# A change to a kernel

A Trainium2 kernel in raw Bass. Each change is traced through the code before it is run; then its result is given, and at the end why.

## The reference

~~~python
import numpy as np
import jax
import jax.numpy as jnp
def _softmax(x, axis=-1):
    return jax.nn.softmax(x, axis=axis)
def _gelu(x):
    return jax.nn.gelu(x, approximate=True)
def _silu(x):
    return jax.nn.silu(x)
def _sigmoid(x):
    return jax.nn.sigmoid(x)
def _layernorm(x, axis=-1, eps=1e-05):
    m = jnp.mean(x, axis=axis, keepdims=True)
    v = jnp.var(x, axis=axis, keepdims=True)
    return (x - m) / jnp.sqrt(v + eps)
def _scatter_add(tgt, idx, src, axis=0):
    return tgt.at[idx].add(src)
def _segment_sum(src, seg, n):
    return jax.ops.segment_sum(src, seg, n)
kernel_name = 'mk_adj_preln_d1_adj_r2_48ab88'
def setup_inputs(seed: int=0):
    np.random.seed(seed)
    _w = jnp.asarray
    def _rec_inputs():
        import jax
        import jax.numpy as jnp
        _gk = jax.random.key(seed)
        x = -0.0005207 + 1.001 * jax.random.normal(jax.random.fold_in(_gk, 1), (8192, 128), jnp.float32)
        _w = (1.0 + jnp.arange(8192, dtype=jnp.float32)) ** (-0.5)
        _w = _w / _w.mean()
        _pij = jnp.clip(0.00195312 * _w[:, None] * _w[None, :], 0.0, 1.0)
        _a = jax.random.uniform(jax.random.fold_in(_gk, 2), (8192, 8192)) < _pij
        adj = _a.astype(jnp.int32)
        return (x, adj)
    x, adj = _rec_inputs()
    def _L0_gnn_setup():
        import jax, jax.numpy as jnp
        import numpy as np
        ALPHA = 0.2
        NEG_INF = -9000000000000000.0
        key = jax.random.key(seed)
        k1, k2, k3, k4 = jax.random.split(key, 4)
        N, F_in, F_out = (4096, 128, 128)
        x = jax.random.normal(k1, (N, F_in), dtype=jnp.float32)
        adj = jax.random.randint(k2, (N, N), 0, 2, dtype=jnp.int32)
        W = jax.random.normal(k3, (F_in, F_out), dtype=jnp.float32) * (1.0 / np.sqrt(F_in))
        a = jax.random.normal(k4, (2 * F_out, 1), dtype=jnp.float32) * 0.05
        return {'x': x, 'adj': adj, 'W': W, 'a': a}
    _L0_gnn_all = _L0_gnn_setup()
    _L0_gnn_in = {k: v for k, v in _L0_gnn_all.items() if k in ('W', 'a')}
    del _L0_gnn_all
    return {'x': x, 'adj': adj, 'L0_gnn_W': _L0_gnn_in['W'], 'L0_gnn_a': _L0_gnn_in['a']}
def reference(x, adj, L0_gnn_W, L0_gnn_a):
    import jax
    import jax.numpy as jnp
    def _L0_gnn_ref(x, adj, W, a):
        import jax, jax.numpy as jnp
        import numpy as np
        ALPHA = 0.2
        NEG_INF = -9000000000000000.0
        h = x @ W
        F_out = h.shape[1]
        a1 = a[:F_out, 0]
        a2 = a[F_out:, 0]
        s1 = h @ a1
        s2 = h @ a2
        e = jax.nn.leaky_relu(s1[:, None] + s2[None, :], negative_slope=ALPHA)
        scores = jnp.where(adj > 0, e, NEG_INF)
        attention = jax.nn.softmax(scores, axis=1)
        h_prime = attention @ h
        return jax.nn.elu(h_prime)
    h = jnp.maximum(_layernorm(x, axis=-1), 0.0)
    x = x + _L0_gnn_ref(h, adj, L0_gnn_W, L0_gnn_a)
    return x
_drawn_inputs = setup_inputs
def setup_inputs(seed=0):
    import zlib
    import numpy as np
    out = dict(_drawn_inputs(seed))
    spreads = {}
    factors = {}
    for name, (base, spread) in spreads.items():
        noise = np.random.default_rng([zlib.crc32(name.encode()), seed]).standard_normal(out[name].shape)
        drawn = base * np.exp(spread * noise) if base else spread * noise
        out[name] = jnp.asarray(drawn.astype(out[name].dtype))
    for name, factor in factors.items():
        out[name] = (out[name] * factor).astype(out[name].dtype)
    return out
~~~

## The kernel

This version passes the check below. Parts that the changes do not touch are left out, as marked.

~~~python
import concourse.bass as bass
from concourse import mybir
from contextlib import ExitStack
dt = mybir.dt
ALU = mybir.AluOpType
ACT = mybir.ActivationFunctionType
AX = mybir.AxisListType
RMAX = bass.bass_isa.ReduceOp.max
ALPHA = 0.2
EPS = 1e-5
PLUS, MINUS = 0x20, 0x10
NOEDGE = PLUS | MINUS
PLUS4, MINUS4 = PLUS * 0x01010101, MINUS * 0x01010101
MINUS_RESCALE = 4.0
FP16_TOP = 32768.0
def build(nc, x, adj, W, a, out):
    N, F = x.shape
    P = 128
    NB = N // P
    NQ = 4
    QC = N // NQ
    NH = 2
    CC = QC // NH
    NS = 4
    NT = CC // 128
    NK = 4
    NJ = NH * NT * NK
    NI = NB // 2
    CH = 2 * NH
    R = F + 1
    CW = CC // 4
    G = NJ // NK
    XP = 4
    GP = G // XP
# ... lines 35 to 40 left out
    with ctx:
        def sb(name, shape, d):
            return ctx.enter_context(nc.sbuf_tensor(name, shape, d))
        def bank(name):
            return ctx.enter_context(nc.psum_tensor(name, [P, 512], f32))
        def sem(name):
            return ctx.enter_context(nc.semaphore(name))
# ... lines 48 to 81 left out
        hn = sb("hn", [P, 4, NQ, F], f32)
# ... lines 83 to 86 left out
        x_sb = uv_flat[:, 0:2 * NB * F].bitcast(f32).rearrange("p (m g f) -> p m g f", g=NQ, f=F)
# ... lines 88 to 94 left out
        UVR = len(uv32)
# ... lines 96 to 99 left out
        ln = early[:, NQ * P:NQ * P + 8 * NB].rearrange("p (i b) -> p i b", b=NB)
# ... lines 101 to 114 left out
        mean_ps = acc_minus[1][:, 0:F]
        x_landed = [sem(f"x_landed{i}") for i in range(XP)]
        w_landed = sem("w_landed")
        adj_landed = [sem(f"adj_landed{q}") for q in range(CH)]
        ident_ready = sem("ident_ready")
        ones_ready = sem("ones_ready")
        weights_step = sem("weights_step")
        pe_weights = sem("pe_weights")
        bound_root = sem("bound_root")
        stats_step = sem("stats_step")
        var_ready = sem("var_ready")
        root_ready = sem("root_ready")
        hn_act = sem("hn_act")
        centred = sem("centred")
        hn_pool = sem("hn_pool")
        turned = sem("turned")
        evac_dve = sem("evac_dve")
        evac_act = sem("evac_act")
        s1_mm = sem("s1_mm")
        s1_transposed = sem("s1_transposed")
        s1_spread_mm = sem("s1_spread_mm")
        s1bias_ready = sem("s1bias_ready")
        s1col_ready = sem("s1col_ready")
# ... lines 138 to 145 left out
        mean_mm = sem("mean_mm")
        rstd_ready = sem("rstd_ready")
        s2_maxima = sem("s2_maxima")
        s2_turned_parts = sem("s2_turned_parts")
# ... lines 150 to 164 left out
        plus_scaled = sem("plus_scaled")
        both_added = sem("both_added")
        sums_ready = sem("sums_ready")
        finish_step = sem("finish_step")
        elu_exp = sem("elu_exp")
        xres_landed = sem("xres_landed")
        result_ready = sem("result_ready")
        result_stored = sem("result_stored")
        FINISH_STEPS = 10
        LOW_DVE = (0, 2, 4, 6)
        S_ACT = 1
        S_DVE = NS - S_ACT
        block = ctx.enter_context(nc.Block())
        def parity(n, q):
            return q % 2 if isinstance(n, int) and n == 0 else q // NH
        def half(n, q):
            return q // 2 if isinstance(n, int) and n == 0 else q % NH
        def load_adj(eng, n, q, quarters):
            for g in quarters:
                eng.dma_start(raw_slot[q][32 * g:32 * g + 32, :, :],
                              adj_view[g, half(n, q), :, 2 * n + parity(n, q), :, :]).then_inc(adj_landed[q], 16)
        def load_x(eng, i, quarters):
            for g in quarters:
                eng.dma_start(x_sb[:, GP * i:GP * (i + 1), g, :], x_quarters[g, :, GP * i:GP * (i + 1), :])\
                    .then_inc(x_landed[i], 16)
        def by_set(group):
            return group.rearrange("f (k g b) -> f k g b", k=NK, g=NQ)
        def by_node(bank_):
            return bank_[:, :].rearrange("f (g b k) -> f k g b", g=NQ, k=NK)
        def by_quarter(row, i):
            return row.rearrange("p (g t) -> p g t", g=NQ)[:, :, NK * XP * i:NK * XP * (i + 1)]
        def lows_dve(gr):
            return len([g for g in LOW_DVE if g <= gr])
        def lows_pool(gr):
            return 2 * (gr + 1) - lows_dve(gr)
        def low_part(eng, gr, w):
            lo = uv[:, NK * gr:NK * gr + NK, 2 * R * w + R:2 * R * w + R + F]
            hi = uv[:, NK * gr:NK * gr + NK, 2 * R * w:2 * R * w + F]
            return eng.tensor_tensor(lo, uv32[gr % UVR][w], hi, ALU.subtract)
        @block.sync
        def _(sp):
            sp.dma_start(w_sb[:, :], W).then_inc(w_landed, 16)
            for i in range(2):
                sp.dma_start(a_sb[:, i:i + 1], a[i * F:(i + 1) * F, :]).then_inc(w_landed, 16)
            for i in range(XP):
                load_x(sp, i, range(NQ))
            for q in range(CH):
                load_adj(sp, 0, q, range(NQ))
            def load_iteration(n):
                for q in range(CH):
                    sp.wait_ge(noedge_dve, CH * n + q - CH + 1)
                    sp.wait_ge(noedge_act, CH * n + q - CH + 1)
                    load_adj(sp, n, q, (0, 1))
# ... lines 218 to 234 left out
        def _(pool):
            pool.memset(ident[:, :], 0.0).then_inc(ident_ready, 1)
            pool.wait_ge(ident_ready, 1)
            pool.affine_select(out=ident[:, :], in_=ident[:, :], compare_op=ALU.not_equal, fill=1.0,
                               base=0, pattern=[[-1, P]], channel_multiplier=1).then_inc(ident_ready, 1)
            pool.wait_ge(ident_ready, 2)
            for g in range(NQ):
                for q in range(NQ):
                    pool.tensor_copy(sel[:, g, q, :], ident[:, 32 * g:32 * g + 32]).then_inc(ident_ready, 1)
            for i in range(XP):
                gr = GP * i + GP - 1
                part = slice(NQ * gr, NQ * gr + NQ)
                def along(row):
                    return ln[:, row, part].rearrange("p (g o) -> p g o", o=1).to_broadcast([P, NQ, F])
                pool.wait_ge(rstd_ready, i + 1)
                if i:
                    pool.wait_ge(turned, gr - 3)
                pool.tensor_tensor(hn[:, gr % 4, :, :], x_sb[:, gr, :, :], along(0), ALU.subtract)\
                    .then_inc(centred, 1)
                pool.wait_ge(centred, i + 1)
                pool.tensor_tensor(hn[:, gr % 4, :, :], hn[:, gr % 4, :, :], along(7), ALU.mult)\
                    .then_inc(hn_pool, 1)
            pool.wait_ge(s2_step, 1)
            pool.partition_all_reduce(small[:, 1:2], small[:, 0:1], P, RMAX).then_inc(s2max_ready, 1)
            for gr in range(G):
                for w in range(1 if gr in LOW_DVE else 2):
                    pool.wait_ge(high_ready, 2 * gr + w + 1)
                    low_part(pool, gr, w).then_inc(low_pool, 1)
        @block.scalar
        def _(act):
            def edge_bytes(n, q, load=None, first=False):
                c = CH * n + q
                slot = q % 2
                if load is not None:
                    act.wait_ge(noedge_dve, c - 1)
                    act.wait_ge(noedge_act, c - 1)
                    load_adj(act, *load, (2, 3))
                act.wait_ge(adj_landed[q], 64 * n + 64)
                if not first:
                    act.wait_ge(code_turned, c - 1)
                act.activation(noedge[:, slot, S_DVE * CC:].bitcast(dt.int8),
                               raw_slot[q][:, S_DVE:, :].rearrange("p s c -> p (s c)"),
                               ACT.Sign, scale=2.0, bias=small[:, 7:8]).then_inc(noedge_act, 1)
            def signs(n, q, groups):
                h, slot = half(n, q), q % 2
                for s in groups:
                    act.activation(code[:, slot, s * CC:(s + 1) * CC], s2row[:, h * CC:(h + 1) * CC],
                                   ACT.Sign, bias=s1bias_at(n, q, s)).then_inc(signs_ready, 1)
            def chunk(n, q, load=None):
                edge_bytes(n, q, load)
                signs(n, q, range(NS))
            def s1bias_at(n, q, s):
                b = 2 * n + parity(n, q)
                return s1bias[:, bass.ds(b, 1), s:s + 1].rearrange("p b s -> p (b s)")
            def scale_plus(pair, par):
                first = isinstance(pair, int) and pair == 0
                act.wait_ge(chunk_summed, CH * pair + (3 + par if first else NH * par + NH))
                act.wait_ge(pair_factors, pair + 1)
                act.activation(scaled_plus[:, par, :], acc_plus[par][:, 0:2 * R], ACT.Copy,
                               scale=a_now[:, par:par + 1]).then_inc(plus_scaled, 1)
            def fetch_factors(pair):
                act.activation(a_now[:, :], a_plus[:, bass.ds(2 * pair, 2)], ACT.Copy)\
                    .then_inc(pair_factors, 1)
            def elu_exponential(pair):
                act.wait_ge(finish_step, FINISH_STEPS * pair + 8)
                act.activation(yexp[:, :, :], ymin[:, :, :], ACT.Exp).then_inc(elu_exp, 1)
            def root(i):
                part = slice(i * NB // XP, (i + 1) * NB // XP)
                act.wait_ge(var_ready, i + 1)
                act.activation(ln[:, 2, part], ln[:, 1, part], ACT.Sqrt).then_inc(root_ready, 1)
            def normalise(gr):
                act.wait_ge(rstd_ready, gr // GP + 1)
                if gr >= 4:
                    act.wait_ge(turned, gr - 3)
                for g in range(NQ):
                    b = NQ * gr + g
                    ins = act.activation(hn[:, gr % 4, g, :], x_sb[:, gr, g, :], ACT.Identity,
                                         scale=ln[:, 7, b:b + 1], bias=ln[:, 3, b:b + 1])
                ins.then_inc(hn_act, 1)
            def evacuate(gr):
                act.wait_ge(turned, gr + 1)
                act.activation(by_set(hn_t[gr]), by_node(work[gr % 4]), ACT.Relu,
                               accum_out=colsum[:, gr:gr + 1]).then_inc(evac_act, 1)
            def s2_rows(i):
                act.wait_ge(s2_mm, i + 1)
                act.activation(s2row[:, 512 * i:512 * (i + 1)].rearrange("p (m b k) -> p m k b", k=NK, b=32),
                               s2_ps[i % 2][:, :].rearrange("p (m k b) -> p m k b", k=NK, b=32),
                               ACT.Copy).then_inc(s2_copied, 1)
            root(0)
            for gr in range(G):
                if gr % GP != GP - 1:
                    normalise(gr)
                if gr % GP == 1 and gr // GP + 1 < XP:
                    root(gr // GP + 1)
                if gr == 3:
                    act.wait_ge(weights_step, 4)
                    act.activation(small[:, 3:4], small[:, 2:3], ACT.Sqrt, scale=float(F)).then_inc(bound_root, 1)
                if gr >= 2 and gr % 2:
                    evacuate(gr - 2)
                if gr in (9, 13):
                    s2_rows(gr // 4 - 2)
            act.wait_ge(minus_one, 1)
            act.activation(small[:, 12:13], small[:, 7:8], ACT.Exp)
            edge_bytes(0, 0, first=True)
            edge_bytes(0, 1, first=True)
            evacuate(G - 1)
            s2_rows(2)
            s2_rows(3)
            act.wait_ge(s1bias_ready, 1)
            signs(0, 0, (0, 1))
            def high_parts(gr):
                for w in range(2):
                    act.wait_ge(uv32_ready, 2 * gr + w + 1)
                    act.activation(uv[:, NK * gr:NK * gr + NK, 2 * R * w:2 * R * w + F],
                                   uv32[gr % UVR][w], ACT.Copy).then_inc(high_ready, 1)
            act.wait_ge(s2_turned_parts, XP)
            act.wait_ge(s2_step, 3)
            act.activation(bexp[:, 0, :], s2_turned[:, :, 0], ACT.Exp, bias=small[:, 4:5]).then_inc(bexp_ready, 1)
# ... lines 353 to 363 left out
            high_parts(4)
            edge_bytes(0, 2, load=(1, 0))
            high_parts(5)
            signs(0, 2, (0,))
# ... lines 368 to 400 left out
            def iteration(n, last=False):
                chunk(n, 0, load=(n, 2))
                fetch_factors(n - 1)
                scale_plus(n - 1, 0)
                chunk(n, 1, load=(n, 3))
                chunk(n, 2, load=None if last else (n + 1, 0))
                scale_plus(n - 1, 1)
                chunk(n, 3, load=None if last else (n + 1, 1))
                elu_exponential(n - 1)
            with act.Fori(2, NI - 1) as n:
                iteration(n)
            iteration(NI - 1, last=True)
            act.wait_ge(plus_scaled, NB - 2)
            fetch_factors(NI - 1)
# ... lines 415 to 418 left out
        def _(dve):
            dve.memset(ones[:, :], 1.0).then_inc(ones_ready, 1)
            dve.memset(small[:, 7:8], -1.0).then_inc(minus_one, 1)
            step = [0]
            def after(ins):
                step[0] += 1
                ins.then_inc(stats_step, 1)
                dve.wait_ge(stats_step, step[0])
            def variances(i):
                part = slice(i * NB // XP, (i + 1) * NB // XP)
                dve.wait_ge(x_landed[i], 16 * NQ)
                for b in range(i * NB // XP, (i + 1) * NB // XP):
                    ins = dve.bn_stats(stats[:, b, :], x_sb[:, b // NQ, b % NQ, :])
                after(ins)
                mean_e, m2_e = stats[:, part, 1], stats[:, part, 2]
                mean_o, m2_o = stats[:, part, 4], stats[:, part, 5]
                dve.tensor_tensor(ln[:, 3, part], mean_e, mean_o, ALU.add)
                dve.tensor_tensor(ln[:, 4, part], mean_e, mean_o, ALU.subtract)
                after(dve.tensor_tensor(ln[:, 5, part], m2_e, m2_o, ALU.add))
                dve.tensor_scalar(ln[:, 0, part], ln[:, 3, part], 0.5, None, ALU.mult)
                dve.tensor_scalar(ln[:, 5, part], ln[:, 5, part], 1.0 / F, EPS, ALU.mult, ALU.add)
                after(dve.tensor_tensor(ln[:, 6, part], ln[:, 4, part], ln[:, 4, part], ALU.mult))
                dve.scalar_tensor_tensor(ln[:, 1, part], ln[:, 6, part], 0.25, ln[:, 5, part],
                                         ALU.mult, ALU.add).then_inc(var_ready, 1)
            def inverse_roots(i):
                part = slice(i * NB // XP, (i + 1) * NB // XP)
                dve.wait_ge(root_ready, i + 1)
                after(dve.reciprocal(ln[:, 3, part], ln[:, 2, part]))
                after(dve.tensor_tensor(ln[:, 4, part], ln[:, 3, part], ln[:, 3, part], ALU.mult))
                after(dve.tensor_tensor(ln[:, 5, part], ln[:, 4, part], ln[:, 1, part], ALU.mult))
                after(dve.tensor_scalar(ln[:, 6, part], ln[:, 5, part], -0.5, 1.5, ALU.mult, ALU.add))
                after(dve.tensor_tensor(ln[:, 7, part], ln[:, 6, part], ln[:, 3, part], ALU.mult))
                dve.scalar_tensor_tensor(ln[:, 3, part], ln[:, 0, part], -1.0, ln[:, 7, part],
                                         ALU.mult, ALU.mult).then_inc(rstd_ready, 1)
            def evacuate(groups):
                for gr in groups:
                    dve.wait_ge(turned, gr + 1)
                    dve.tensor_scalar(by_set(hn_t[gr]), by_node(work[gr % 4]), 0.0, None, ALU.max, ALU.add,
                                      accum_out=colsum[:, gr:gr + 1]).then_inc(evac_dve, 1)
            def weights():
                dve.wait_ge(w_landed, 48)
                dve.tensor_tensor(w_sq, w_sb[:, :], w_sb[:, :], ALU.mult).then_inc(weights_step, 1)
                dve.wait_ge(pe_weights, 1)
                dve.tensor_copy(w_t, misc_ps[:, 0:F]).then_inc(weights_step, 1)
            def weights_end():
                dve.wait_ge(ones_ready, 1)
                dve.wait_ge(pe_weights, 3)
                for i in range(2):
                    ins = dve.tensor_scalar(wa_rep[:, i, :], ones[:, 0:32], misc_ps[:, 128 + i:129 + i], None,
                                            ALU.mult)
                ins.then_inc(weights_step, 1)
                dve.reduce_max(small[:, 2:3], misc_ps[:, 256:256 + F], AX.X).then_inc(weights_step, 1)
            def bound():
                dve.wait_ge(bound_root, 1)
                dve.tensor_scalar(h_bound[:, :], small[:, 3:4], 1e-30, None, ALU.max).then_inc(weights_step, 1)
                dve.wait_ge(weights_step, 5)
                dve.reciprocal(small[:, 6:7], h_bound[:, :]).then_inc(weights_step, 1)
            def s1_turn(i):
                dve.wait_ge(s1_mm, i + 1)
                if i:
                    dve.wait_ge(s1_spread_mm, i)
                dve.transpose(s1_turned[:, :, :], s1_ps[:, :].rearrange("p (t a) -> p t a", a=32))\
                    .then_inc(s1_transposed, 1)
            def s1_copy(i):
                dve.wait_ge(s1_spread_mm, i + 1)
                dve.tensor_copy(by_quarter(s1bias[:, :, :].rearrange("p b s -> p (b s)"), i),
                                by_quarter(s1b_ps, i)).then_inc(s1bias_ready, 1)
            def s2_largest(i):
                dve.wait_ge(s2_copied, i + 1)
                dve.reduce_max(small[:, 8 + i:9 + i], s2row[:, 512 * i:512 * (i + 1)], AX.X).then_inc(s2_maxima, 1)
            def s2_turn(i):
                if i == 0:
                    dve.wait_ge(hn_act, GP - 1)
                    dve.wait_ge(hn_pool, 1)
                dve.transpose(s2_turned[:, 16 * i:16 * (i + 1), :].rearrange("p (t k) a -> p t k a", k=NK),
                              s2row[:, 512 * i:512 * (i + 1)].rearrange("p (t b k) -> p t k b", b=32, k=NK))\
                    .then_inc(s2_turned_parts, 1)
            def denominators(h):
                sets = slice(NJ // NH * h, NJ // NH * (h + 1))
                for w in range(2):
                    dve.tensor_scalar(uv[:, sets, 2 * R * w + F], bexp[:, w, sets], FP16_TOP, None,
                                      ALU.mult).then_inc(den_ready, 1)
                dve.wait_ge(den_ready, 4 * h + 2)
                for w in range(2):
                    dve.scalar_tensor_tensor(uv[:, sets, 2 * R * w + R + F], bexp[:, w, sets], FP16_TOP,
                                             uv[:, sets, 2 * R * w + F], ALU.mult, ALU.subtract)\
                        .then_inc(den_ready, 1)
            def constants():
                dve.wait_ge(s1bias_ready, XP)
                for s in range(NS):
                    rows = slice(32 * s, 32 * s + 32)
                    ins = dve.tensor_copy(s1col[rows, :], s1bias[rows, :, s])
                ins.then_inc(s1col_ready, 1)
                dve.wait_ge(s1col_ready, 1)
                dve.tensor_scalar(zmax[:, 0, :], s1col[:, :], small[:, 1:2], None, ALU.add).then_inc(s2_step, 1)
                dve.wait_ge(s2_step, 4)
                dve.tensor_scalar(zmax[:, 1, :], zmax[:, 0, :], 1.0 - ALPHA, 0.0, ALU.mult, ALU.min)\
                    .then_inc(s2_step, 1)
                dve.tensor_scalar(zmax[:, 2, :], zmax[:, 0, :], ALPHA - 1.0, 0.0, ALU.mult, ALU.min)\
                    .then_inc(s2_step, 1)
            def edge_bytes(n, q, first=False):
                c = CH * n + q
                slot = q % 2
                dve.wait_ge(adj_landed[q], 64 * n + 64)
                if not first:
                    dve.wait_ge(code_ready, c - 1)
                dve.tensor_scalar(noedge[:, slot, 0:S_DVE * CC],
                                  raw_slot[q][:, 0:S_DVE, :].rearrange("p s c -> p (s c)"),
                                  0.0, float(NOEDGE), ALU.is_le, ALU.mult).then_inc(noedge_dve, 1)
            def codes(n, q):
                c = CH * n + q
                slot = q % 2
                dve.wait_ge(noedge_dve, c + 1)
                dve.wait_ge(noedge_act, c + 1)
                dve.wait_ge(signs_ready, NS * c + NS)
                dve.scalar_tensor_tensor(code_words[slot], code_words[slot], MINUS4, noedge_words[slot],
                                         ALU.bitwise_xor, ALU.bitwise_or).then_inc(code_ready, 1)
            def masks(n, q, first=False):
                c = CH * n + q
                slot = q % 2
# ... lines 539 to 549 left out
            def chunk(n, q):
                edge_bytes(n, q)
                codes(n, q)
                masks(n, q)
            def add_minus(b, par):
                dve.wait_ge(plus_scaled, b + 1)
                dve.scalar_tensor_tensor(both[:, par, :], acc_minus[par][:, 0:2 * R], a_minus[:, bass.ds(b, 1)],
                                         scaled_plus[:, par, :], ALU.mult, ALU.add).then_inc(both_added, 1)
                dve.wait_ge(both_added, b + 1)
                dve.tensor_tensor(sums[:, par, :], both[:, par, 0:R], both[:, par, R:2 * R],
                                  ALU.add).then_inc(sums_ready, 1)
            def finish(pair):
                base = FINISH_STEPS * pair
                dve.wait_ge(sums_ready, 2 * pair + 2)
                dve.tensor_scalar(empty[:, :], sums[:, :, F], 0.0, None, ALU.is_equal).then_inc(finish_step, 1)
                dve.scalar_tensor_tensor(den[:, :], sums[:, :, F], 0.0, sums[:, :, F],
                                         ALU.is_equal, ALU.add).then_inc(finish_step, 1)
                dve.wait_ge(finish_step, base + 2)
                dve.reciprocal(rden[:, :], den[:, :]).then_inc(finish_step, 1)
                dve.wait_ge(finish_step, base + 3)
                dve.tensor_scalar(rscale[:, :], rden[:, :], h_bound[:, :], None, ALU.mult).then_inc(finish_step, 1)
                dve.wait_ge(finish_step, base + 4)
                for par in range(2):
                    dve.tensor_scalar(fallback[:, par, :], mean_h[:, :], empty[:, par:par + 1], None,
                                      ALU.mult).then_inc(finish_step, 1)
                dve.wait_ge(finish_step, base + 6)
                for par in range(2):
                    ins = dve.scalar_tensor_tensor(y[:, par, :], sums[:, par, 0:F], rscale[:, par:par + 1],
                                                   fallback[:, par, :], ALU.mult, ALU.add)
                ins.then_inc(finish_step, 1)
                dve.wait_ge(finish_step, base + 7)
                dve.tensor_scalar(ymin[:, :, :], y[:, :, :], 0.0, None, ALU.min).then_inc(finish_step, 1)
            def finish_elu(pair):
                base = FINISH_STEPS * pair
                dve.wait_ge(elu_exp, pair + 1)
                dve.tensor_scalar(yexp[:, :, :], yexp[:, :, :], -1.0, None, ALU.add).then_inc(finish_step, 1)
                dve.wait_ge(finish_step, base + 9)
                dve.scalar_tensor_tensor(elu1[:, :, :], y[:, :, :], 0.0, yexp[:, :, :],
                                         ALU.max, ALU.add).then_inc(finish_step, 1)
                dve.wait_ge(finish_step, base + 10)
                dve.wait_ge(xres_landed, 16 * pair + 16)
            def put_result(pair, first=False):
                if not first:
                    dve.wait_ge(result_stored, 16 * pair)
                dve.tensor_tensor(result[:, :, :], elu1[:, :, :], xres[:, :, :], ALU.add)\
                    .then_inc(result_ready, 1)
            variances(0)
            inverse_roots(0)
            weights()
            variances(1)
            weights_end()
            evacuate((0,))
            inverse_roots(1)
            bound()
            variances(2)
            evacuate((2,))
            inverse_roots(2)
            evacuate((4,))
            variances(3)
            inverse_roots(3)
            evacuate((6,))
            s1_turn(0)
            edge_bytes(0, 0, first=True)
            evacuate((8,))
            s2_largest(0)
            s2_turn(0)
            s1_copy(0)
            evacuate((10,))
            s1_turn(1)
            s2_largest(1)
            s2_turn(1)
            evacuate((12,))
            s1_copy(1)
            edge_bytes(0, 1, first=True)
            evacuate((14,))
            s1_turn(2)
            s2_largest(2)
            s2_turn(2)
            s2_largest(3)
            dve.wait_ge(s2_maxima, XP)
            dve.reduce_max(small[:, 0:1], small[:, 8:12], AX.X).then_inc(s2_step, 1)
            s2_turn(3)
            dve.wait_ge(s2max_ready, 1)
            dve.tensor_scalar(small[:, 4:5], small[:, 1:2], -1.0, None, ALU.mult).then_inc(s2_step, 1)
            dve.tensor_scalar(small[:, 5:6], small[:, 1:2], -ALPHA, None, ALU.mult).then_inc(s2_step, 1)
            dve.wait_ge(evac_act, G // 2)
            dve.wait_ge(evac_dve, G // 2)
            dve.reduce_sum(colmean[:, :], colsum[:, :], AX.X).then_inc(mean_step, 1)
            dve.wait_ge(mean_step, 1)
            dve.tensor_scalar(colmean_rep, ones[:, :], colmean[:, :], 1.0 / N,
                              ALU.mult, ALU.mult).then_inc(mean_step, 1)
            dve.wait_ge(bexp_ready, 2)
            dve.wait_ge(weights_step, 6)
            for w in range(2):
                dve.tensor_scalar(bscaled[:, w, :], bexp[:, w, :], small[:, 6:7], FP16_TOP,
                                  ALU.mult, ALU.mult).then_inc(bscaled_ready, 1)
            dve.wait_ge(bscaled_ready, 2)
            def scaled_factors(gr):
                dve.wait_ge(h_mm, gr + 1)
                if gr >= UVR:
                    dve.wait_ge(low_pool, lows_pool(gr - UVR))
                    dve.wait_ge(low_dve, lows_dve(gr - UVR))
                h4 = work[gr % 4][:, :].rearrange("p (k f) -> p k f", k=NK)
                for w in range(2):
                    factor = bscaled[:, w, NK * gr:NK * gr + NK].rearrange("p (k o) -> p k o", o=1)\
                        .to_broadcast([P, NK, F])
                    dve.tensor_tensor(uv32[gr % UVR][w], h4, factor, ALU.mult).then_inc(uv32_ready, 1)
            def low(gr):
                dve.wait_ge(high_ready, 2 * gr + 2)
                low_part(dve, gr, 1).then_inc(low_dve, 1)
# ... lines 660 to 701 left out
            dve.wait_ge(aexp_ready, 2)
            dve.tensor_scalar(a_minus[:, :], a_minus[:, :], MINUS_RESCALE, None, ALU.mult).then_inc(aexp_ready, 1)
            dve.wait_ge(aexp_ready, 3)
            add_minus(0, 0)
            add_minus(1, 1)
            def iteration(n, first=False):
                if not first:
                    chunk(n, 0)
                chunk(n, 1)
                if not first:
                    add_minus(2 * n - 1, 1)
                finish(n - 1)
                chunk(n, 2)
                chunk(n, 3)
                finish_elu(n - 1)
                put_result(n - 1, first=first)
                add_minus(2 * n, 0)
            iteration(1, first=True)
            with dve.Fori(2, NI) as n:
                iteration(n)
# ... lines 722 to 725 left out
        @block.tensor
        def _(pe):
            pe.wait_ge(w_landed, 48)
            pe.wait_ge(ident_ready, 2)
            pe.transpose(misc_ps[:, 0:F], w_sb[:, :], ident[:, :]).then_inc(pe_weights, 1)
            pe.wait_ge(weights_step, 2)
            pe.matmul(misc_ps[:, 256:256 + F], ones[:, :], w_sq, start=True, stop=True)\
                .then_inc(pe_weights, 1)
            pe.matmul(misc_ps[:, 128:130], w_t, a_sb[:, :], start=True, stop=True).then_inc(pe_weights, 1)
            def evacuated(upto):
                if upto >= 1:
                    pe.wait_ge(evac_dve, (upto + 1) // 2)
                if upto >= 2:
                    pe.wait_ge(evac_act, upto // 2)
            def quarters_of(i):
                part = hn_t_low if i < 2 else hn_t_high[:, :, :]
                sets = part.rearrange("f m (k g b) -> f g (m k) b", k=NK, g=NQ)
                nodes = part.rearrange("f m (k g b) -> f g m b k", k=NK, g=NQ)
                first = GP * (i % 2)
                return sets[:, :, NK * first:NK * (first + GP), :], nodes[:, :, first:first + GP, :, :]
            def s2_along(i):
                evacuated(4 * i + 4)
                if i >= 2:
                    pe.wait_ge(s2_copied, i - 1)
                for g in range(NQ):
                    ins = pe.matmul(s2_ps[i % 2][32 * g:32 * g + 32, :], wa_rep[:, 1, :],
                                    quarters_of(i)[0][:, g, :, :], start=True, stop=True)
                ins.then_inc(s2_mm, 1)
            def s1_along(i):
                if i:
                    pe.wait_ge(s1_transposed, i)
                for g in range(NQ):
                    ins = pe.matmul(s1_ps[32 * g:32 * g + 32, :], wa_rep[:, 0, :],
                                    quarters_of(i)[1][:, g, :, :, :], start=True, stop=True)
                ins.then_inc(s1_mm, 1)
            def s1_spread(i):
                pe.wait_ge(s1_transposed, i + 1)
                if i:
                    pe.wait_ge(s1bias_ready, i)
                pe.wait_ge(ident_ready, 2 + NQ * NQ)
                for g in range(NQ):
                    ins = pe.matmul(by_quarter(s1b_ps, i)[:, g, :], sel[:, g, :, :].rearrange("p q a -> p (q a)"),
                                    s1_turned[:, :, 0], start=True, stop=True)
                ins.then_inc(s1_spread_mm, 1)
            def h_group(gr):
                if gr >= 4:
                    pe.wait_ge(uv32_ready, 2 * gr - 6)
                for k in range(NK):
                    ins = pe.matmul(work[gr % 4][:, P * k:P * (k + 1)], hn_t[gr][:, P * k:P * (k + 1)],
                                    w_sb[:, :], start=True, stop=True)
                ins.then_inc(h_mm, 1)
            for gr in range(G):
                if gr % GP == GP - 1:
                    pe.wait_ge(hn_pool, gr // GP + 1)
                else:
                    pe.wait_ge(hn_act, gr + 1 - gr // GP)
                evacuated(gr - 3)
                for k in range(NQ):
                    ins = pe.transpose(work[gr % 4][:, P * k:P * (k + 1)], hn[:, gr % 4, k, :], ident[:, :])
                ins.then_inc(turned, 1)
                if gr == GP + 2:
                    pe.wait_ge(weights_step, 4)
                if gr % GP == 2 and gr >= GP:
                    s2_along(gr // GP - 1)
                    s1_along(gr // GP - 1)
                if gr % GP == 0 and gr >= 2 * GP:
                    s1_spread(gr // GP - 2)
            s2_along(XP - 1)
            h_group(0)
            h_group(1)
            s1_along(XP - 1)
            s1_spread(XP - 2)
            h_group(2)
            h_group(3)
            s1_spread(XP - 1)
            pe.wait_ge(mean_step, 2)
            pe.matmul(mean_ps, colmean_rep, w_sb[:, :], start=True, stop=True).then_inc(mean_mm, 1)
            plus8 = [plus[:, i, :].bitcast(dt.float8e4).rearrange("p (t i k) -> p t k i", t=NT, k=NK)
                     for i in range(2)]
            minus8 = [minus[:, i, :].bitcast(dt.float8e4).rearrange("p (t i k) -> p t k i", t=NT, k=NK)
                      for i in range(2)]
            def products(par, slot, gr):
                for k in range(NK):
                    j = NK * gr + k
                    ends = dict(start=(j == 0), stop=(j == NJ - 1))
                    pe.matmul(acc_plus[par][:, 0:2 * R], plus8[slot][:, gr % NT, k, :], uv[:, j, 0:2 * R], **ends)
                    ins = pe.matmul(acc_minus[par][:, 0:2 * R], minus8[slot][:, gr % NT, k, :],
                                    uv[:, j, 2 * R:4 * R], **ends)
                return ins
            def chunk(n, q):
                pe.wait_ge(masks_ready, 2 * CH * n + 2 * q + 2)
                pe.ldweights(uv[:, 0, 0:P], tile_position=(0, 0))
                for t in range(NT):
                    ins = products(q // NH, q % 2, NT * (q % NH) + t)
                ins.then_inc(chunk_summed, 1)
            pe.wait_ge(s2_copied, XP)
            pe.wait_ge(s1bias_ready, XP)
            def first_products(par, gr):
                pe.wait_ge(low_pool, lows_pool(gr))
                pe.wait_ge(low_dve, lows_dve(gr))
                if gr % NT == 0:
                    pe.wait_ge(den_ready, 4 * (gr // NT) + 4)
                    pe.wait_ge(masks_ready, 4 * (gr // NT) + 2 * par + 2)
                ins = products(par, par, gr)
                if gr % NT == NT - 1:
                    ins.then_inc(chunk_summed, 1)
# ... lines 832 to 850 left out
_INS = ['x', 'adj', 'L0_gnn_W', 'L0_gnn_a']
def kernel(**inputs):
# ... lines 853 to 857 left out
    for name in _INS:
        arr = _np.ascontiguousarray(inputs[name])
        arrays[f"in_{name}_dram"] = arr
        args.append(nc.dram_tensor(f"in_{name}_dram", arr.shape, mybir.dt.from_np(arr.dtype),
                                   kind="ExternalInput").ap())
    args.append(nc.dram_tensor("out_dram", tuple(inputs['x'].shape), dt.float32, kind="ExternalOutput").ap())
# ... lines 864 to 867 left out
~~~

## The check

Each version is built for the chip and then run in the instruction-level simulator with its race detector on. The run must end, and the outputs must be finite and agree with the reference within bounds. A version can fail by a data race, a semaphore race, a deadlock, NaN or inf, wrong values, a read of memory that it has not written, or a refusal by the build. The simulator fills memory that was never written with NaN and refuses most reads of bytes that still belong to an earlier tile.

## Change 1, to the kernel above

~~~diff
--- before.py
+++ after.py
@@ -125,7 +125,7 @@
         var_ready = sem("var_ready")
         root_ready = sem("root_ready")
         hn_act = sem("hn_act")
-        centred = sem("centred")
+        scaled = sem("scaled")
         hn_pool = sem("hn_pool")
         turned = sem("turned")
         evac_dve = sem("evac_dve")
@@ -171,6 +171,8 @@
         result_ready = sem("result_ready")
         result_stored = sem("result_stored")
         FINISH_STEPS = 10
+        POOL_GROUPS = (2, 3, 6, 7, 10, 11, 15)
+        DVE_EVACS = (13, 15)
         LOW_DVE = (0, 2, 4, 6)
         S_ACT = 1
         S_DVE = NS - S_ACT
@@ -193,6 +195,19 @@
             return bank_[:, :].rearrange("f (g b k) -> f k g b", g=NQ, k=NK)
         def by_quarter(row, i):
             return row.rearrange("p (g t) -> p g t", g=NQ)[:, :, NK * XP * i:NK * XP * (i + 1)]
+        def pool_groups(gr):
+            return len([g for g in POOL_GROUPS if g <= gr])
+        def wait_normalised(eng, gr):
+            eng.wait_ge(hn_act, gr + 1 - pool_groups(gr))
+            if pool_groups(gr):
+                eng.wait_ge(hn_pool, pool_groups(gr))
+        def evacs_dve(gr):
+            return len([g for g in DVE_EVACS if g <= gr])
+        def wait_evacuated(eng, gr):
+            if evacs_dve(gr):
+                eng.wait_ge(evac_dve, evacs_dve(gr))
+            if gr + 1 > evacs_dve(gr):
+                eng.wait_ge(evac_act, gr + 1 - evacs_dve(gr))
         def lows_dve(gr):
             return len([g for g in LOW_DVE if g <= gr])
         def lows_pool(gr):
@@ -241,18 +256,17 @@
             for g in range(NQ):
                 for q in range(NQ):
                     pool.tensor_copy(sel[:, g, q, :], ident[:, 32 * g:32 * g + 32]).then_inc(ident_ready, 1)
-            for i in range(XP):
-                gr = GP * i + GP - 1
-                part = slice(NQ * gr, NQ * gr + NQ)
+            for i, gr in enumerate(POOL_GROUPS):
                 def along(row):
-                    return ln[:, row, part].rearrange("p (g o) -> p g o", o=1).to_broadcast([P, NQ, F])
-                pool.wait_ge(rstd_ready, i + 1)
-                if i:
+                    return ln[:, row, NQ * gr:NQ * gr + NQ].rearrange("p (g o) -> p g o", o=1)\
+                        .to_broadcast([P, NQ, F])
+                pool.wait_ge(rstd_ready, gr // GP + 1)
+                if gr >= 4:
                     pool.wait_ge(turned, gr - 3)
-                pool.tensor_tensor(hn[:, gr % 4, :, :], x_sb[:, gr, :, :], along(0), ALU.subtract)\
-                    .then_inc(centred, 1)
-                pool.wait_ge(centred, i + 1)
-                pool.tensor_tensor(hn[:, gr % 4, :, :], hn[:, gr % 4, :, :], along(7), ALU.mult)\
+                pool.tensor_tensor(hn[:, gr % 4, :, :], x_sb[:, gr, :, :], along(7), ALU.mult)\
+                    .then_inc(scaled, 1)
+                pool.wait_ge(scaled, i + 1)
+                pool.tensor_tensor(hn[:, gr % 4, :, :], hn[:, gr % 4, :, :], along(3), ALU.add)\
                     .then_inc(hn_pool, 1)
             pool.wait_ge(s2_step, 1)
             pool.partition_all_reduce(small[:, 1:2], small[:, 0:1], P, RMAX).then_inc(s2max_ready, 1)
@@ -322,14 +336,14 @@
                                ACT.Copy).then_inc(s2_copied, 1)
             root(0)
             for gr in range(G):
-                if gr % GP != GP - 1:
+                if gr not in POOL_GROUPS:
                     normalise(gr)
                 if gr % GP == 1 and gr // GP + 1 < XP:
                     root(gr // GP + 1)
-                if gr == 3:
+                if gr == 4:
                     act.wait_ge(weights_step, 4)
                     act.activation(small[:, 3:4], small[:, 2:3], ACT.Sqrt, scale=float(F)).then_inc(bound_root, 1)
-                if gr >= 2 and gr % 2:
+                if gr >= 2 and gr - 2 not in DVE_EVACS:
                     evacuate(gr - 2)
                 if gr in (9, 13):
                     s2_rows(gr // 4 - 2)
@@ -337,7 +351,9 @@
             act.activation(small[:, 12:13], small[:, 7:8], ACT.Exp)
             edge_bytes(0, 0, first=True)
             edge_bytes(0, 1, first=True)
-            evacuate(G - 1)
+            for gr in (G - 2, G - 1):
+                if gr not in DVE_EVACS:
+                    evacuate(gr)
             s2_rows(2)
             s2_rows(3)
             act.wait_ge(s1bias_ready, 1)
@@ -432,23 +448,23 @@
                 after(ins)
                 mean_e, m2_e = stats[:, part, 1], stats[:, part, 2]
                 mean_o, m2_o = stats[:, part, 4], stats[:, part, 5]
-                dve.tensor_tensor(ln[:, 3, part], mean_e, mean_o, ALU.add)
                 dve.tensor_tensor(ln[:, 4, part], mean_e, mean_o, ALU.subtract)
-                after(dve.tensor_tensor(ln[:, 5, part], m2_e, m2_o, ALU.add))
-                dve.tensor_scalar(ln[:, 0, part], ln[:, 3, part], 0.5, None, ALU.mult)
+                dve.tensor_tensor(ln[:, 5, part], m2_e, m2_o, ALU.add)
+                after(dve.tensor_tensor(ln[:, 0, part], mean_e, mean_o, ALU.add))
                 dve.tensor_scalar(ln[:, 5, part], ln[:, 5, part], 1.0 / F, EPS, ALU.mult, ALU.add)
-                after(dve.tensor_tensor(ln[:, 6, part], ln[:, 4, part], ln[:, 4, part], ALU.mult))
-                dve.scalar_tensor_tensor(ln[:, 1, part], ln[:, 6, part], 0.25, ln[:, 5, part],
-                                         ALU.mult, ALU.add).then_inc(var_ready, 1)
+                after(dve.scalar_tensor_tensor(ln[:, 6, part], ln[:, 4, part], 0.25, ln[:, 4, part],
+                                               ALU.mult, ALU.mult))
+                dve.tensor_tensor(ln[:, 1, part], ln[:, 6, part], ln[:, 5, part], ALU.add).then_inc(var_ready, 1)
             def inverse_roots(i):
                 part = slice(i * NB // XP, (i + 1) * NB // XP)
                 dve.wait_ge(root_ready, i + 1)
                 after(dve.reciprocal(ln[:, 3, part], ln[:, 2, part]))
                 after(dve.tensor_tensor(ln[:, 4, part], ln[:, 3, part], ln[:, 3, part], ALU.mult))
-                after(dve.tensor_tensor(ln[:, 5, part], ln[:, 4, part], ln[:, 1, part], ALU.mult))
-                after(dve.tensor_scalar(ln[:, 6, part], ln[:, 5, part], -0.5, 1.5, ALU.mult, ALU.add))
-                after(dve.tensor_tensor(ln[:, 7, part], ln[:, 6, part], ln[:, 3, part], ALU.mult))
-                dve.scalar_tensor_tensor(ln[:, 3, part], ln[:, 0, part], -1.0, ln[:, 7, part],
+                after(dve.scalar_tensor_tensor(ln[:, 5, part], ln[:, 4, part], -0.5, ln[:, 1, part],
+                                               ALU.mult, ALU.mult))
+                after(dve.scalar_tensor_tensor(ln[:, 7, part], ln[:, 5, part], 1.5, ln[:, 3, part],
+                                               ALU.add, ALU.mult))
+                dve.scalar_tensor_tensor(ln[:, 3, part], ln[:, 0, part], -0.5, ln[:, 7, part],
                                          ALU.mult, ALU.mult).then_inc(rstd_ready, 1)
             def evacuate(groups):
                 for gr in groups:
@@ -488,8 +504,7 @@
                 dve.reduce_max(small[:, 8 + i:9 + i], s2row[:, 512 * i:512 * (i + 1)], AX.X).then_inc(s2_maxima, 1)
             def s2_turn(i):
                 if i == 0:
-                    dve.wait_ge(hn_act, GP - 1)
-                    dve.wait_ge(hn_pool, 1)
+                    wait_normalised(dve, GP - 1)
                 dve.transpose(s2_turned[:, 16 * i:16 * (i + 1), :].rearrange("p (t k) a -> p t k a", k=NK),
                               s2row[:, 512 * i:512 * (i + 1)].rearrange("p (t b k) -> p t k b", b=32, k=NK))\
                     .then_inc(s2_turned_parts, 1)
@@ -597,43 +612,36 @@
             inverse_roots(0)
             weights()
             variances(1)
+            inverse_roots(1)
             weights_end()
-            evacuate((0,))
-            inverse_roots(1)
+            variances(2)
             bound()
-            variances(2)
-            evacuate((2,))
             inverse_roots(2)
-            evacuate((4,))
             variances(3)
             inverse_roots(3)
-            evacuate((6,))
             s1_turn(0)
-            edge_bytes(0, 0, first=True)
-            evacuate((8,))
             s2_largest(0)
             s2_turn(0)
             s1_copy(0)
-            evacuate((10,))
+            edge_bytes(0, 0, first=True)
             s1_turn(1)
             s2_largest(1)
             s2_turn(1)
-            evacuate((12,))
             s1_copy(1)
-            edge_bytes(0, 1, first=True)
-            evacuate((14,))
+            evacuate((13,))
             s1_turn(2)
+            evacuate((15,))
             s2_largest(2)
             s2_turn(2)
             s2_largest(3)
             dve.wait_ge(s2_maxima, XP)
             dve.reduce_max(small[:, 0:1], small[:, 8:12], AX.X).then_inc(s2_step, 1)
             s2_turn(3)
+            edge_bytes(0, 1, first=True)
             dve.wait_ge(s2max_ready, 1)
             dve.tensor_scalar(small[:, 4:5], small[:, 1:2], -1.0, None, ALU.mult).then_inc(s2_step, 1)
             dve.tensor_scalar(small[:, 5:6], small[:, 1:2], -ALPHA, None, ALU.mult).then_inc(s2_step, 1)
-            dve.wait_ge(evac_act, G // 2)
-            dve.wait_ge(evac_dve, G // 2)
+            wait_evacuated(dve, G - 1)
             dve.reduce_sum(colmean[:, :], colsum[:, :], AX.X).then_inc(mean_step, 1)
             dve.wait_ge(mean_step, 1)
             dve.tensor_scalar(colmean_rep, ones[:, :], colmean[:, :], 1.0 / N,
@@ -732,11 +740,6 @@
             pe.matmul(misc_ps[:, 256:256 + F], ones[:, :], w_sq, start=True, stop=True)\
                 .then_inc(pe_weights, 1)
             pe.matmul(misc_ps[:, 128:130], w_t, a_sb[:, :], start=True, stop=True).then_inc(pe_weights, 1)
-            def evacuated(upto):
-                if upto >= 1:
-                    pe.wait_ge(evac_dve, (upto + 1) // 2)
-                if upto >= 2:
-                    pe.wait_ge(evac_act, upto // 2)
             def quarters_of(i):
                 part = hn_t_low if i < 2 else hn_t_high[:, :, :]
                 sets = part.rearrange("f m (k g b) -> f g (m k) b", k=NK, g=NQ)
@@ -744,7 +747,7 @@
                 first = GP * (i % 2)
                 return sets[:, :, NK * first:NK * (first + GP), :], nodes[:, :, first:first + GP, :, :]
             def s2_along(i):
-                evacuated(4 * i + 4)
+                wait_evacuated(pe, GP * i + GP - 1)
                 if i >= 2:
                     pe.wait_ge(s2_copied, i - 1)
                 for g in range(NQ):
@@ -775,11 +778,9 @@
                                     w_sb[:, :], start=True, stop=True)
                 ins.then_inc(h_mm, 1)
             for gr in range(G):
-                if gr % GP == GP - 1:
-                    pe.wait_ge(hn_pool, gr // GP + 1)
-                else:
-                    pe.wait_ge(hn_act, gr + 1 - gr // GP)
-                evacuated(gr - 3)
+                wait_normalised(pe, gr)
+                if gr >= 4:
+                    wait_evacuated(pe, gr - 4)
                 for k in range(NQ):
                     ins = pe.transpose(work[gr % 4][:, P * k:P * (k + 1)], hn[:, gr % 4, k, :], ident[:, :])
                 ins.then_inc(turned, 1)
~~~

### Trace

**Step 1, the hunks.**
1. Semaphore `centred` becomes `scaled`.
2. `POOL_GROUPS`, `DVE_EVACS` are added.
3. `wait_normalised` (hn_act, hn_pool) and `wait_evacuated` (evac_dve, evac_act) are added.
4. Pool normalises seven groups as x·ln7 + ln3, in `hn` slot gr%4.
5. ACT normalises the other nine; the weight-norm Sqrt moves to gr 4; ACT evacuates every bank but those of 13 and 15.
6. ACT's tail evacuates 14.
7. `variances` and `inverse_roots` use the `ln` rows differently.
8. `s2_turn(0)` waits through `wait_normalised(dve, 3)`.
9. The DVE sequence is reordered; both `edge_bytes` move later.
10. PE loses `evacuated` and uses the helpers in `s2_along` and the transposes.

**Step 2, arithmetic of `ln`.** Is the bias still −mean·rstd? Row 0 now holds mean_e+mean_o, twice the mean. The last line of `inverse_roots` gives (row0·−0.5)·row7 = −mean·rstd. Variance: row 4 is the difference d, row 6 = (d·0.25)·d, row 5 = M2/F + EPS, row 1 = row6+row5, as before. Newton: row 5 = (y²·−0.5)·v, row 7 = (row5+1.5)·y, which is y(1.5−0.5vy²). The values agree.

**Step 3, hazards inside those rows.** In `variances`, rows 4 and 5 are written with no increment, and `after(...)` on row 0 follows. Does that cover them? The Trainium skill's Vector page warns that a same-engine read-after-write with nothing between is unsafe, and says that one intervening DVE op or a semaphore removes it; its PSUM page calls the VectorE queue strict FIFO. Row 5 has the row 0 op and its completion wait after it before the in-place scaling; row 4 has more. The scaled row 5 is followed by `after` on row 6 before row 1 reads it. Row 1 passes through `var_ready`, ACT's root and `root_ready`. In `inverse_roots` each link has `after`, and row 3 is rewritten only after the row 7 op that read it has finished. Readers wait on `rstd_ready`, incremented by the final op. No gap remains here. `along(0)` has gone, so no outside reader needs row 0 to be the mean.

**Step 4, Pool's loop.** First trip: i=0, gr=2, rstd_ready≥1, slot 2 unused; the product increments `scaled` to 1, Pool waits for 1, the add increments `hn_pool`. Middle: gr=7, rstd_ready≥2, turned≥4, so group 3 has left slot 3. Last: i=6, gr=15, rstd_ready≥4, turned≥12, so group 11 has left slot 3. The completion wait lies between the two Pool ops. Operands are SBUF fp32 with the same broadcast shape as before, legal for GpSimd. `gr` in `along` is used within its own trip.

**Step 5, counts of normalised groups.** ACT's order is 0,1,4,5,8,9,12,13,14. PE's thresholds (act, pool): gr 0 gives (1, none), gr 2 (2,1), gr 3 (2,2), gr 4 (3,2), gr 7 (4,4), gr 11 (6,6), gr 14 (9,6), gr 15 (9,7). Each names exactly the groups up to gr. Each semaphore has one incrementing engine, in order, so no other increment can satisfy a wait early. For `s2_turn(0)`, (2,2) means groups 0 to 3, the set that the old (3,1) meant; a stale 3 would have demanded group 4, and it was replaced.

**Step 6, counts of evacuations.** ACT evacuates 0–12, then 14; DVE 13, then 15. The transpose of gr=4 waits evac_act≥1, gr=12 waits ≥9, gr=15 waits ≥12 (groups 0–11). Thus bank gr%4 is free each time. `s2_along(0)` waits act≥4, `(1)` 8, `(2)` 12, `(3)` act≥14 and dve≥2, all sixteen. `h_group(0)` to `(3)` follow that on PE, so rewriting the work banks is ordered after both readers. DVE reading bank 1 (group 13) or 3 (group 15) while ACT reads bank 2 (group 14) is no collision. `wait_evacuated(dve, 15)` before `reduce_sum(colmean)` takes act 14, dve 2: every `colsum` column is written.

**Step 7, a cycle early on?** DVE's `bound()` precedes `inverse_roots(2)` and waits for the Sqrt at ACT's gr 4. Ahead of that, ACT needs `root(1)` (variances(1) done), `evacuate(0)`, `evacuate(1)` (turned 2) and `normalise(4)` (rstd_ready 2, issued before `bound`). weights_step 4 is made by `weights_end`, also earlier; it waits pe_weights 3, which needs only weights_step 2. Closed by that order. `inverse_roots(2)` needs `root(2)` at gr 5, after `evacuate(2)`: turned 3, Pool group 2, rstd_ready 1.

**Step 8, middle.** `inverse_roots(3)` needs `root(3)` at ACT gr 9, placed after `evacuate(6)` (turned 7) and before `evacuate(7)`. PE at gr 6 runs `s2_along(0)` with act≥4, given by `evacuate(3)` at ACT gr 5. At gr 8 PE runs `s1_spread(0)` and waits for DVE's `s1_turn(0)`, which follows `inverse_roots(3)`; turned 7 came earlier, so ACT can reach `root(3)`. `s2_largest(0)` needs `s2_rows(0)`, after turned 8, already counted. No cycle.

**Step 9, end.** PE gr 12 wants s1_transposed 2: `s1_turn(1)` precedes `s2_largest(1)`, whose `s2_rows(1)` sits at ACT gr 13 after turned 12. `evacuate((13,))` needs turned 14: normalise(13) with rstd_ready 4, act≥10 by `evacuate(9)`. PE gr 14 then runs `s2_along(2)` (act≥12, s2_copied 1) and `s1_along(2)`, letting `s1_turn(2)` go. `evacuate((15,))` needs turned 16: Pool 15 wants turned 12. ACT's tail `evacuate(14)` wants turned 15. `s2_along(3)` wants s2_copied 2 and all evacuations; `s2_largest(3)` comes after DVE's evacuations. It drains.

**Step 10, moved `edge_bytes`.** `edge_bytes(0, 1, first=True)` waits only for adj_landed[1]=64, whose DMAs the sync queue issues with no wait. ACT's `edge_bytes(0, 2, load=(1, 0))` requires noedge_dve≥1, already given by chunk 0. The order chunk 0, chunk 1 on DVE is kept, so `noedge_dve` values keep their meaning. Both writes occur later than before, so an overlay under `noedge` would be freer.

**Step 11, overlays.** `x_sb` lies in `uv_flat`. DVE's evacuate(15) waits turned 16, which follows hn_act 9 and hn_pool 7, so later `uv` writes follow every x read. The declarations of `s2_turned`, `hn_t_low`, `early` and of PSUM names are left out, as are parts of ACT, DVE and PE; no printed line there uses `centred` or the removed helper. misc_ps keeps its guard `weights_step` 4 at gr 6.

**Step 12, weighing.** No printed fault was found. The riskiest new access is DVE's `s2_turn(0)` write, closed by `wait_normalised(dve, GP - 1)` with (2,2); next is the reuse of work banks, closed by `wait_evacuated(pe, gr - 4)`. A fault would have to come from an unseen overlay or an unseen wait on the changed counts. The forecast is a pass.

Verdict before the run: it passes the check (chance of passing: 87 in 100).

### Result

The version passed the check.

## Why change 1 passed

A near version deadlocked:

~~~text
DeadlockException: Deadlock detected!
simulate(): machine quiescent with 57 timeline(s) still parked — deadlock:
  core 0 I-1505: parked on SemWait { wait: SyncWait { sync_type: semaphore, id: 122, ant_name: Some("evac_act"), wait_mode: sem_ge_imm, wait_value: Some(4), wait_reg: None }, receive_overhead_ns: 29 }
  core 0 I-239: parked on SemWait { wait: SyncWait { sync_type: semaphore, id: 137, ant_name: Some("rstd_ready"), wait_mode: sem_ge_imm, wait_value: Some(3), wait_reg: None }, receive_overhead_ns: 8 }
[cut]
~~~

From that version to this one:

~~~diff
--- before.py
+++ after.py
@@ -341,5 +341,5 @@
                 if gr % GP == 1 and gr // GP + 1 < XP:
                     root(gr // GP + 1)
-                if gr == 5:
+                if gr == 4:
                     act.wait_ge(weights_step, 4)
                     act.activation(small[:, 3:4], small[:, 2:3], ACT.Sqrt, scale=float(F)).then_inc(bound_root, 1)
@@ -615,6 +615,6 @@
             inverse_roots(1)
             weights_end()
+            variances(2)
             bound()
-            variances(2)
             inverse_roots(2)
             variances(3)
~~~

The riskiest place is the handshake around the weight-norm Sqrt. `bound()` on DVE waits for `bound_root`, which ACT increments after that Sqrt. At `gr` 5 ACT also issues `root(2)`, which waits `var_ready` 3 from `variances(2)`.

In the near version the Sqrt stood under `if gr == 5:`, after `root(2)` in the loop body, and DVE ran `bound()` before `variances(2)`. ACT therefore waited in `root(2)` for `variances(2)`, while DVE waited in `bound()` for a Sqrt queued behind `root(2)`.

The message fits. `evacuate(3)`, the fourth `evac_act` increment, follows at ACT `gr` 5, so I-1505 parked on `evac_act` 4 is likely PE in `s2_along(0)`. `rstd_ready` 3 comes from `inverse_roots(2)`, so I-239 is likely Pool before group 10. The printed part of the message does not show the ACT and DVE waits themselves.

The passing version has `if gr == 4:`, ahead of `root(2)`, and also `variances(2)` before `bound()`. By the code either edit alone breaks the cycle (not run separately). The original kernel had the Sqrt at `gr == 3`.

The deciding rule comes from the code: each engine stops at its own `wait_ge`, so an increment queued behind a wait cannot feed what that wait depends on.

On a chip. No chip run of this version is shown, and a pass in the simulator leaves that open.

The trace in hindsight. The forecast was right. Step 7 decided it: it placed the Sqrt at ACT `gr` 4, ahead of `root(2)` at `gr` 5, and traced the main waits ahead of the Sqrt to work issued before `bound()`. It did not mention that `variances(2)` now also precedes `bound()`, a second protection.

One phrase in step 7 is brief but holds: pe_weights 3 "needs only weights_step 2". PE also waits `w_landed` 48 and `ident_ready` 2, but ahead of its first `pe_weights` increment, which `weights_step` 2 already requires. The counts in steps 5, 6, 8 and 9 recount correctly.

Step 11 and the end of step 10 rested on left-out overlays. The pass settles those doubts for the simulator only.

To carry over. When a cross-engine handshake is moved inside interleaved per-engine loops, list the waits standing ahead of the incrementing instruction on its own engine, and check that none depends on work the waiting engine has queued behind that handshake.
